# A change to a kernel

A Trainium2 kernel in raw Bass. Each change is traced through the code before it is run; then its result is given, and at the end why.

## The inputs

From the reference program:

~~~python
kernel_name = 'mk_xattn_ffn_d2_seqx_r4_c2a5bc'
~~~

The reference program's inputs, by name, type and shape:

~~~text
x: float32 [2, 1024, 256]
ctx_768: float32 [2, 77, 192]
mask_BxS2_bk0: bool [2, 77]
L0_xattn_ln_x_g: float32 [192]
L0_xattn_ln_x_b: float32 [192]
L0_xattn_ln_l_g: float32 [256]
L0_xattn_ln_l_b: float32 [256]
L0_xattn_qn_g: float32 [64]
L0_xattn_kn_g: float32 [64]
L0_xattn_Wq: float32 [256, 256]
L0_xattn_Wkv: float32 [512, 192]
L0_xattn_Wlkv: float32 [512, 256]
L0_xattn_Wo: float32 [256, 256]
L0_xattn_bo: float32 [256]
L0_ffn_W1: float32 [1024, 256]
L0_ffn_b1: float32 [1024]
L0_ffn_W2: float32 [256, 1024]
L0_ffn_b2: float32 [256]
L0_ffn_scale: float32 []
L1_xattn_Wq: float32 [256, 512]
L1_xattn_Wk: float32 [192, 512]
L1_xattn_Wv: float32 [192, 512]
L1_xattn_Wo: float32 [512, 256]
L1_xattn_bo: float32 [256]
L1_ffn_router_w: float32 [8, 256]
L1_ffn_w1: float32 [8, 256, 1024]
L1_ffn_b1: float32 [8, 1024]
L1_ffn_w2: float32 [8, 1024, 256]
L1_ffn_b2: float32 [8, 256]
~~~

## The kernel

This version passes the check below. Parts that the changes do not touch are left out, as marked.

~~~python
from contextlib import ExitStack
import concourse.bass as bass
from concourse import mybir
F32 = mybir.dt.float32
F32R = mybir.dt.float32r
BF16 = mybir.dt.bfloat16
I32 = mybir.dt.int32
U32 = mybir.dt.uint32
U8 = mybir.dt.uint8
ALU = mybir.AluOpType
ACT = mybir.ActivationFunctionType
AX = mybir.AxisListType
# ... lines 13 to 21 left out
SIZE = {F32: 4, F32R: 4, I32: 4, U32: 4, BF16: 2, U8: 1}
# ... lines 23 to 62 left out
def build(nc, A, out, y_dram):
    with ExitStack() as root:
# ... lines 65 to 67 left out
        bank = [ps[:, i, :] for i in range(8)]
        base = (nc.sbuf_base + 63) // 64 * 64
# ... lines 70 to 81 left out
        R0 = Arena(base)
# ... lines 83 to 106 left out
        gc = RP("gc", [SC, 2, DC])
        ctxT = RP("ctxT", [128, 2, SC + 1])
        qkn = RP("qkn", [128, 8, 4, 2, DH])
        kcn = RP("kcn", [SC, H0, 2, DH])
        qkr = [RP("qkr0", [128, 4, 256])]
        sq = [RP(f"sq{i}", [128, 256]) for i in range(2)]
        ssq = RP("ssq", [128, 3, 2, 16])
        ssc = RP("ssc", [SC, 3, H0])
        kc = RP("kc", [128, 82])
        RA = Arena(RP.at)
        wo_at = RA.at
        wo = [RA(f"wo{i}", [128, 2, D], F32R)[:, :, :] for i in range(2)]
        sqc = Arena(RA.at)("sqc", [SC, 256])
        OT = [[RA(f"OT{j}{i}", [128, D], F32R) for i in range(2)] for j in range(2)]
        qa_at = RA.at
        QA = RA("QA", [128, H0, S], F32R)
        QB = RA("QB", [65, H0, S], F32R)
        KA = RA("KA", [128, H0, NK], F32R)
        va_at = RA.at
        VA = [RA("VA0", [128, 9, H0, 65])]
        KB = RA("KB", [65, H0, NK], F32R)
        VA.append(RA("VA1", [128, 9, H0, 65]))
        gg = RA("gg", [128, 3])
        mrow = RA("mrow", [128, B, 80], U8)
        mcol8 = RA("mcol8", [SC, B], U8)
        mcol = RA("mcol", [SC, B])
        mx = RA("mx", [128, 2, 8], F32R)
        PT = [RA(f"PT{i}", [128, 512]) for i in range(4)]
        on_at = RA.at
        ON = [RA("ON0", [128, 8, D]), Arena(va_at)("ON1", [128, 8, D])]
        stage = Arena(on_at)
        wo_in, wv_in = (stage(n, [128, 2, D])[:, :, :] for n in ("wo_in", "wv_in"))
        wqk_in = stage("wqk_in", [128, 2, 512])[:, :, :]
        row0 = RA("row0", [128, D])
        rec = RA("rec", [128, 8])
        qkr.append(RA("qkr1", [128, 4, 256]))
        HALVES = [(wqk, wqk_in, slice(0, 256)), (wv, wv_in, slice(0, 256)), (wqk, wqk_in, slice(256, 512)), (wo, wo_in, slice(0, 256))]
        s2 = Arena(R0.at)
        w1 = s2("w1", [128, 2, FF])
        lrow = s2("lrow", [128, 16, D], F32R)
        w1e = [s2(f"w1e{i}", [128, 2, FF], F32R) for i in range(2)]
        b1c = s2("b1c", [128, 8])
        scl = s2("scl", [128, 1])
        htmp2 = s2("htmp2", [128, 512])
        assert s2.at <= wo_at
        s2 = Arena(qa_at)
        hT = [[s2(f"hT{j}{i}", [128, 8, 512], F32R) for i in range(2)] for j in range(2)]
        w2 = s2("w2", [128, 8, D])
        w2e = [s2(f"w2e{i}", [128, 8, D], F32R) for i in range(2)]
        htmp = [s2(f"htmp{i}", [128, 512]) for i in range(2)] + [htmp2]
        lsp = s2("lsp", [17, 512])
        rows17 = [t[0:17, :] for t in (tsp[1], lsp)]
        s3 = Arena(R0.at)
        wqT = s3("wqT", [128, 4, D])
        wkv = s3("wkv", [128, 2, 2, 512])
        wo1 = s3("wo1", [128, 4, D])
        cT = s3("cT", [128, 2, B, 80])
        KD = s3("KD", [128, B, 4, 2 * SC])
        sm = s3("sm", [128, 3, 3, 8])
        xf = s3("xf", [128, 2, 512])
        yr = s3("yr", [128, 4, D])
        WK = [s3(f"WK{i}", [128, B, 2, 616], F32R) for i in range(2)]
        assert s3.at <= qa_at
        s3 = Arena(qa_at)
        VW = [s3(f"VW{i}", [128, B, 5, D], F32R) for i in range(2)]
        VD = s3("VD", [128, 4 * 770])
        assert s3.at - 4 * (3080 - 2464) <= qa_at + 32768
        Pb = [s3(f"Pb{i}", [128, 640]) for i in range(3)]
        PT1 = [[s3(f"PTx{i}{j}", [128, 5, 128], F32R) for j in range(2)] for i in range(2)]
        wr_at = nc.sbuf_usable_end // 64 * 64 - 16384
        yr2 = s3("yr2", [128, 4, D])
        xf2 = s3("xf2", [128, 2, 512])
        assert s3.at <= wr_at
        sc_at = wr_at - 15 * 1024
        assert s3.at <= sc_at
        sC = Arena(sc_at)
        sc = sC("sc", [128, NT, NE])
        ss = sC("ss", [128, 2, NT])
        tri = sC("tri", [128, 2, 128], BF16)
        same = sC("same", [128, 128], BF16)
        ones = sC("ones", [128, 128])
        io = sC("io", [128, 128], I32)
        cj = sC("cj", [128, 10], I32)
        slots = sC("slots", [128, 128], BF16)
        vals = sC("vals", [128, NT, NE, 6], BF16)
        gres = sC("gres", [128, 2, 4, NE])
        rep = sC("rep", [128, 8, 8, B, NE])
        scT = sC("scT", [128, 1024])
        assert sC.at <= wr_at
        sW = Arena(wr_at)
        wr = [sW(f"wr{j}", [128, 2048]) for j in range(2)]
        scb = sc[:, :, :].rearrange("p (b t) e -> p b t e", b=B)
        s4 = Arena(R0.at)
        mk = s4("mk", [128, 2, 128])
        mkb = s4("mkb", [128, 3, NT, NE], BF16)
        cnd = s4("cnd", [128, 4], I32)
        cnt = s4("cnt", [128, 1])
        flag = s4("flag", [128, 1], BF16)
        pos = s4("pos", [128, NT, NE])
        place = s4("place", [128, NT, NE])
        blk = s4("blk", [128, NT, NE, 3])
        past = s4("past", [128, NT, NE])
        oh = [s4(f"oh{b}", [128, 8, 128], BF16) for b in range(B)]
        bv = [s4(f"bv{i}", [128, NT, 3, 5], BF16) for i in range(2)]
        idx = s4("idx", [128, NE, 5], U32)
        gate = s4("gate", [128, NE, 5])
        wh1 = [s4(f"wh1{k}", [128, 2048], F32R) for k in range(2)]
        wh2 = [[a(f"wh2{i}{k}", [128, 2048], F32R) for k in range(2)] for i, a in enumerate((s4, Arena(base)))]
        gt = [s4(f"gt{i}", [128, 5, D]) for i in range(2)]
        GT = [[s4(f"GT{i}{j}", [128, 2, 516], F32R) for j in range(2)] for i in range(2)]
        he = [s4(f"he{i}", [128, 8, 516], F32R) for i in range(2)]
        het = [s4(f"het{i}", [128, 516]) for i in range(2)]
        ye = [s4(f"ye{i}", [128, 5, D]) for i in range(2)]
        yT = s4("yT", [128, 2, 516])
        assert s4.at <= sc_at
        def normed_tile(r, i):
            return yr[:, i, :] if r < 3 else yr2[:, 2 * (r - 3) + i, :]
        def turned(r, k, i):
            return xf[:, k, 128 * i:128 * i + 128] if r < 3 else xf2[:, k, 256 * (r - 3) + 128 * i:256 * (r - 3) + 128 * i + 128]
        def turns(r):
            return 2 * r + 2 if r < 3 else r + 4
        yd = y_dram.rearrange("(t p) d -> p t d", p=128)
        od = out.rearrange("(t p) d -> p t d", p=128)
        d_x = [sem(f"d_x{g}") for g in range(4)]
        d_ln = sem("d_ln")
        d_wqk = sem("d_wqk")
        d_wv = sem("d_wv")
        d_ctx = sem("d_ctx")
        d_w = sem("d_w")
        d_rows = sem("d_rows")
        d_mrow = [sem(f"d_mrow{i}") for i in range(4)]
        d_f = sem("d_f")
        d_w2 = sem("d_w2")
        d_lrow = [sem(f"d_lrow{b}") for b in range(B)]
        d_kv = sem("d_kv")
        d_qo = sem("d_qo")
        d_rt = sem("d_rt")
        d_yd = sem("d_yd")
        d_out = sem("d_out")
        d_we = [sem(f"d_we{j}") for j in range(2)]
        d_gat = [[sem(f"d_gat{j}{c}") for c in range(2)] for j in range(2)]
        d_scat = sem("d_scat")
        g_init = sem("g_init")
        g_one = sem("g_one")
        g_st = sem("g_st")
        g_rstd = sem("g_rstd")
        g_row = sem("g_row")
        g_nmr = sem("g_nmr")
        g_wlo = sem("g_wlo")
        g_bo = sem("g_bo")
        g_rq = sem("g_rq")
        g_rc = sem("g_rc")
        g_kcn = sem("g_kcn")
        g_w1e = sem("g_w1e")
        g_hT = sem("g_hT")
        g_w2e = sem("g_w2e")
        g_zero = sem("g_zero")
        g_lz = sem("g_lz")
        g_kz = sem("g_kz")
        g_pb = sem("g_pb")
        g_con = sem("g_con")
        g_vals = sem("g_vals")
        g_gz = sem("g_gz")
        g_wh = sem("g_wh")
        p_xt = sem("p_xt")
        p_cT = sem("p_cT")
        p_kv = sem("p_kv")
        p_qk = sem("p_qk")
        p_v = sem("p_v")
        p_ht = sem("p_ht")
        p_kc = sem("p_kc")
        p_mx = sem("p_mx")
        p_oT = sem("p_oT")
        p_s = sem("p_s")
        p_pv = sem("p_pv")
        p_wo = sem("p_wo")
        p_le = sem("p_le")
        p_h = sem("p_h")
        p_y = sem("p_y")
# ... lines 286 to 312 left out
        v_con = sem("v_con")
# ... lines 314 to 328 left out
        v_rnd = sem("v_rnd")
# ... lines 330 to 372 left out
        def tensor_program(pe):
# ... lines 374 to 847 left out
            for n in range(10):
# ... lines 849 to 851 left out
                if n == 0:
                    pe.wait_ge(v_con, 2)
                pe.matmul(bank[6][:, 0:1], same[:, :], flag[:, :], start=True, stop=True).then_inc(p_sel, 1)
            pe.wait_ge(v_sel, 11)
            pe.wait_ge(g_con, 2)
# ... lines 857 to 987 left out
        def vector_program(v):
            made = {"st": 0}
            def step(op):
                op.then_inc(v_st, 1)
                made["st"] += 1
            def settle():
                v.wait_ge(v_st, made["st"])
            def norm(k, src, n0, n, P=128, twice=False):
# ... lines 996 to 1007 left out
                v.tensor_scalar(rs[0:P, n0:n0 + n], mv[0:P, n0:n0 + n, 1], scale, eps, ALU.mult, ALU.add).then_inc(v_var, 1)
                yield
            def centred(dst, src, i):
                return v.tensor_scalar(dst, src, mv[:, i, 0:1], rs[:, i:i + 1], ALU.subtract, ALU.mult)
# ... lines 1012 to 1039 left out
            def ctx(b):
# ... lines 1041 to 1043 left out
                step(v.tensor_scalar(zc, ctx0[:, b, :], mv[0:SC, 4 * b, 0:1], rs[0:SC, 4 * b:4 * b + 1], ALU.subtract, ALU.mult))
                settle()
                step(v.tensor_tensor(zc, zc, gc[:, 0, :], ALU.mult))
# ... lines 1047 to 1053 left out
                v.tensor_scalar(ssc[:, 1, :], ssc[:, 0, :], 1.0 / DH, 1e-16, ALU.mult, ALU.max).then_inc(v_mc, 1)
# ... lines 1055 to 1059 left out
                v.tensor_tensor(kcn[:, :, 0, :], bank[m][0:SC, 0:256].rearrange("p (h d) -> p h d", h=H0),
                                ssc[:, 2, :].unsqueeze(2).to_broadcast([SC, H0, DH]), ALU.mult).then_inc(v_kcn, 1)
                yield
            def proj(b, p, with_v):
                P = 2 * b + p
                def squares(i):
# ... lines 1066 to 1069 left out
                    v.tensor_scalar(ssq[:, 1, gi, c], ssq[:, 0, gi, c], 1.0 / DH, 1e-16, ALU.mult, ALU.max).then_inc(v_ms, 1)
                def normed(gi):
# ... lines 1072 to 1074 left out
                    v.tensor_tensor(qkn[:, 4 * gi:4 * gi + 4, :, :, :].rearrange("p t h a d -> p (t h) a d"),
                                    qkr[gi][:, :, :].rearrange("p t (h d) -> p (t h) d", d=DH).unsqueeze(2).to_broadcast([128, 16, 2, DH]),
                                    ssq[:, 2, gi, :].unsqueeze(2).unsqueeze(3).to_broadcast([128, 16, 2, DH]),
                                    ALU.mult).then_inc(v_qkn, 1)
# ... lines 1079 to 1090 left out
            def head(b, h, pick):
                H, n = 4 * b + h, 0
                for gi in range(2):
# ... lines 1094 to 1102 left out
                    v.scalar_tensor_tensor(KA[64:128, h, c], bank[m][64:128, :], gg[64:128, 2:3], f(KA[64:128, h, c]),
                                           ALU.mult, ALU.subtract).then_inc(v_ka, 1)
# ... lines 1105 to 1107 left out
                    v.tensor_scalar(kc[:, 80:81], bank[m][:, 0:1], gg[:, 2:3], None, ALU.mult).then_inc(v_kc, 1)
# ... lines 1109 to 1112 left out
                    v.tensor_scalar(kc[:, 0:SC], bank[m][:, 0:SC], gg[:, 2:3], None, ALU.mult).then_inc(v_kx, 1)
# ... lines 1114 to 1139 left out
            def attention(hi):
                b, h = HEADS[hi]
                def on(hf):
# ... lines 1143 to 1149 left out
                    v.tensor_tensor(ON[b][:, 4 * hf:4 * hf + 4, DH * h:DH * h + DH], res[:, :, 0:64],
                                    r_.unsqueeze(2).to_broadcast([128, 4, DH]), ALU.mult).then_inc(v_on, 1)
# ... lines 1152 to 1198 left out
            def w1_lora(b, pick):
                for n in range(4):
# ... lines 1201 to 1210 left out
                    v.scalar_tensor_tensor(tsp[1 - n % 2][:, :], bank[pick(n)], scl[:, 0:1], w1[:, k, 512 * a:512 * a + 512],
                                           ALU.mult, ALU.add).then_inc(v_we, 1)
                    yield
            def w2_lora(b, pairs):
                for k in range(2):
                    yield
                    j = pairs[k][0]
                    for r in range(4):
# ... lines 1219 to 1232 left out
                        op = v.scalar_tensor_tensor(tsp[r // 2][:, hc].rearrange("p (i a) -> p i a", i=4), pin, scl[:, 0:1],
                                                    w2[:, kt, :].rearrange("p (i a) -> p i a", i=4), ALU.mult, ALU.add)
# ... lines 1235 to 1293 left out
            def moments(n0, n):
# ... lines 1295 to 1299 left out
                v.tensor_scalar(nmr[:, n0:n0 + n], mv[:, n0:n0 + n, 0], -1.0, None, ALU.mult)
                v.tensor_scalar(rs[:, n0:n0 + n], mv[:, n0:n0 + n, 1], 1.0, 1e-5, ALU.mult, ALU.add).then_inc(v_var, 1)
# ... lines 1302 to 1316 left out
                v.tensor_tensor(Pb[n % 3][:, 0:616].rearrange("p (u h s) -> p u h s", u=2, h=4), pin,
                                sv.unsqueeze(3).to_broadcast([128, 2, 4, SC]), ALU.subtract).then_inc(v_sub, 1)
            def normed(n):
                v.wait_ge(a_exp, 144 + n + 1)
                step(v.tensor_reduce(sm[:, n % 3, 1, :], Pb[n % 3][:, 0:616].rearrange("p (h s) -> p h s", h=H1), AX.X, ALU.add))
                settle()
                v.reciprocal(sm[:, n % 3, 2, :], sm[:, n % 3, 1, :]).then_inc(v_rec, 1)
            def product(n):
                v.wait_ge(p_pv, 144 + n + 1)
                if n % 4 == 0:
                    v.wait_ge(a_z, n // 4 + 1)
                v.tensor_tensor(x[:, n, :], bank[1 + n % 2][:, 0:256], x[:, n, :], ALU.add).then_inc(v_x1, 1)
                v.wait_ge(v_x1, n + 1)
                step(v.bn_stats(stats[:, n, :], x[:, n, :]))
            def attention1(g):
                if g == 0:
                    scores(0)
                    scores(1)
                    yield
                    normed(0)
                    normed(1)
                    yield
                src = ps[:, 6:8, :].rearrange("p u n -> p (u n)")[:, 0:640].rearrange("p (c n) -> p c n", c=5)
                for t in range(4):
                    n = 4 * g + t
                    if n + 2 < NT:
                        scores(n + 2)
                    yield
                    v.wait_ge(a_pT, n + 1)
                    v.tensor_tensor(PT1[n % 2][1][:, :, :], src, f(PT1[n % 2][0][:, :, :]), ALU.subtract).then_inc(v_pT, 1)
                    yield
                    if n:
                        product(n - 1)
                        yield
                    if n + 2 < NT:
                        normed(n + 2)
                    yield
                if g == 3:
                    product(NT - 1)
            def route_norm(r):
                t0, n = ROUTE[r]
                moments(t0, n)
                yield
                v.wait_ge(g_rstd, NORM["r", r])
                if 0 < r < 3:
                    v.wait_ge(p_rT, 2 * r)
                    v.wait_ge(d_yd, 16 * r)
                for i in range(1, n, 2):
                    op = centred(normed_tile(r, i), x[:, t0 + i, :], t0 + i)
                    if i == n - 1:
                        op.then_inc(v_z, 1)
                    yield
                if n == 2:
                    yield
            def route_pick(r, lb):
                t0, n = ROUTE[r]
                yield from idle(3)
                ts = slice(t0, t0 + n)
                lv = bank[lb][:, 0:8 * n].rearrange("p (t e) -> p t e", t=n)
                ls, s4_ = lg[:, ts, :], sc[:, ts, :]
                wide = ss[:, 0, ts].unsqueeze(2).to_broadcast([128, n, NE])
                v.wait_ge(p_rl, r + 1)
                step(v.tensor_reduce(ss[:, 0, ts], lv, AX.X, ALU.max))
                settle()
                v.tensor_tensor(ls, lv, wide, ALU.subtract).then_inc(v_lg, 1)
                yield
                v.wait_ge(a_el, r + 1)
                step(v.tensor_reduce(ss[:, 1, ts], ls, AX.X, ALU.add))
                settle()
                step(v.reciprocal(ss[:, 0, ts], ss[:, 1, ts]))
                settle()
                v.tensor_tensor(s4_, ls, wide, ALU.mult).then_inc(v_sc, 1)
                v.wait_ge(v_sc, r + 1)
                v.tensor_copy(rep[:, t0 % 8:t0 % 8 + n, :, t0 // 8, :],
                              s4_.unsqueeze(2).to_broadcast([128, n, 8, NE])).then_inc(v_rep, 1)
                yield
            def constants():
                yield
                v.wait_ge(g_con, 3)
                step(v.tensor_scalar(io[:, :], io[:, :], 15, None, ALU.bitwise_and))
                settle()
                step(v.tensor_scalar(same[:, :], io[:, :], 0, None, ALU.is_equal))
                settle()
                v.memset(same[0:16, :], 0.0).then_inc(v_con, 1)
                yield
                v.wait_ge(g_con, 5)
                step(v.tensor_scalar(io[:, 0:10], io[:, 0:10], 4, None, ALU.logical_shift_right))
                settle()
                v.tensor_tensor(cj[:, :], io[:, 0:10], io[:, 10:20], ALU.logical_shift_left).then_inc(v_con, 1)
                yield
            drain(moments_x(0), centre(0), moments_x(1), split(0), centre(1))
            v.wait_ge(d_w, 160)
            v.scalar_tensor_tensor(gg[:, 2:3], gg[:, 0:1], DH ** -0.5, gg[:, 1:2], ALU.mult, ALU.mult)
            step(v.tensor_copy(mcol[:, :], mcol8[:, :]))
            settle()
            v.tensor_scalar(mcol[:, :], mcol[:, :], 1.0, -NEG, ALU.subtract, ALU.mult)
            v.tensor_scalar(mrow[:, :, 0:SC], mrow[:, :, 0:SC], 0, None, ALU.is_equal)
            v.memset(mrow[:, :, SC:80], 1)
            v.memset(kc[:, :], 0.0).then_inc(v_init, 1)
            made["ctx_bank"] = 0
            drain(moments_c(0))
            p_, h_, c_ = proj(0, 0, False), head(0, 0, lambda n: (6, 7, 2, 3, 4)[n]), ctx(0)
            steps(p_, 2)
            drain(split(1))
            steps(c_, 1)
            steps(p_, 6)
            steps(c_, 2)
            steps(p_, 1)
            steps(c_, 1)
            steps(h_, 1)
            steps(p_, 1)
            drain(p_, h_, c_)
            for qt in range(4):
                max_tile(0, qt, 3 * (qt % 2))
            drain(head(0, 1, lambda n: 3 + n % 2))
            made["unit"] = 0
            made["ctx_bank"] = 3
            beside = [spaced(proj(0, 1, False), head(0, 2, side)), both(moments_x(2), spaced(head(0, 3, side)), centre(2), moments_x(3), centre(3), moments_c(1), split(2),
                           spaced(split(3)), spaced(ctx(1))),
                      spaced(proj(1, 0, True), head(1, 0, side)),
                      both(spaced(head(1, 1, side)), idle(5), outputs(0, range(4), side)),
                      spaced(proj(1, 1, False), head(1, 2, side)),
                      both(spaced(head(1, 3, side)), outputs(0, range(4, 8), side)),
                      spaced(lnf(0, side), lnf(1, side)),
                      both(spaced(w1_lora(0, side)), idle(6), outputs(1, range(4), side))]
            for hi in range(8):
                merge(attention(hi), (beside[hi], SIDE_RATE[hi]))
                drain(beside[hi])
            two = lambda n: n % 2
            sd, wl, ln_ = outputs(1, range(4, 8), lambda n: 2 * n), both(idle(4), w2_lora(0, ((3, 4), (0, 1)))), both(idle(1), lnf_moments(2), idle(6), lnf_centre(2))
            merge(ffn1(0), (sd, 1.2), (wl, 1.0), (ln_, 1.0))
            merge(ffn1(1), (sd, 1.2), (wl, 1.0), (ln_, 1.0))
            drain(sd, wl, ln_)
            sd = both(lnf_low(2, two), w1_lora(1, two), lnf(3, two))
            merge(ffn2(0, (5, 6)), (sd, 1.3))
            merge(ffn2(1, (5, 6)), (sd, 1.3))
            drain(sd)
            sd, ns_ = w2_lora(1, ((0, 1), (2, 3))), both(idle(4), norm_n(0), idle(2), norm_n(1))
            merge(ffn1(2), (sd, 0.5), (ns_, 1.0))
            merge(ffn1(3), (sd, 0.5))
            drain(sd)
            q_ = lambda n: (0, 3)[n % 2]
            sd = keys_values(q_)
            merge(ffn2(2, (5, 6)), (sd, 1.0))
            sd, ns_ = both(sd, queries(0, q_)), both(idle(2), norm_n(2))
            vw_ = values_out((1, 2))
            merge(ffn2(3, (5, 6)), (sd, 1.8), (vw_, 0.8), (ns_, 1.0))
            drain(sd, vw_, norm_n(3))
            sd, cs_ = queries(1, q_), constants()
            merge(attention1(0), (sd, 0.6), (cs_, 0.5))
            drain(sd, cs_)
            for g in range(1, 3):
                qs = queries(g + 1, q_)
                rs_ = both(idle(6 if g == 1 else 3), route_norm(g - 1), idle(3 if g == 1 else 6), route_pick(g - 1, 0))
                merge(attention1(g), (qs, 0.6), (rs_, 1.0))
                drain(qs, rs_)
            rs_ = both(idle(3), route_norm(2), idle(8), route_pick(2, 0))
            merge(attention1(3), (rs_, 1.0), (both(idle(12), route_norm(3)), 1.0))
            last_routes(rs_, route_norm(4), route_pick(3, 7), route_pick(4, 6))
            P_, E_, C_, Q_ = (cnd[:, i:i + 1] for i in range(4))
            v.wait_ge(a_scT, 3)
            v.wait_ge(p_repT, 3)
            v.tensor_copy(C_, cj[:, 0:1])
            step(v.memset(P_, 0))
            settle()
            for n in range(10):
                step(v.tensor_scalar(rep[:, :, :, :, :].rearrange("p a r b e -> p (a r b e)"), scT[:, :], C_.bitcast(F32), 0.0,
# ... lines 1484 to 1498 stand in the diff
            def per_expert(ap):
                return ap.rearrange("p (b e) -> p b e", b=B).unsqueeze(2).to_broadcast([128, B, 8, NE])
            need = mk[:, 1, 0:16]
            posf = pos[:, :, :].rearrange("p t e -> p (t e)")
            v.tensor_scalar(mk[:, 0, 0:16], ident[:, 0:16], C_.bitcast(F32), None, ALU.mult).then_inc(v_sel, 1)
            v.wait_ge(p_sel, 10 + 1)
            v.tensor_tensor(bte(mkb[:, 1]), scb, per_expert(bank[6][:, 0:16]), ALU.is_equal).then_inc(v_sel, 1)
            v.tensor_tensor(bte(mkb[:, 0]), scb, per_expert(bank[6][:, 0:16]), ALU.is_gt).then_inc(v_sel, 1)
            v.wait_ge(p_sel, 11 + 2)
            step(v.tensor_scalar(need, bank[4][:, 0:16], -1.0, float(CAP), ALU.mult, ALU.add))
            settle()
            step(v.tensor_tensor(bte(mkb[:, 2]), bank[5][:, 0:128].rearrange("p (b t e) -> p b t e", b=B, e=NE),
                                 per_expert(need), ALU.is_lt))
            settle()
            step(v.tensor_tensor(mkb[:, 2], mkb[:, 2], mkb[:, 1], ALU.mult))
            settle()
            v.tensor_tensor(mkb[:, 2], mkb[:, 2], mkb[:, 0], ALU.add).then_inc(v_sel, 1)
            v.wait_ge(p_sel, 11 + 3)
            step(v.scalar_tensor_tensor(posf, bank[5][:, 0:128], 1.0, mkb[:, 2].rearrange("p t e -> p (t e)"), ALU.add, ALU.mult))
            settle()
            v.tensor_scalar(posf, posf, 1.0, None, ALU.subtract).then_inc(v_sel, 1)
            v.wait_ge(v_sel, 11 + 4)
            v.tensor_scalar(blk[:, :, :, 2], pos[:, :, :], 255.5, None, ALU.is_ge)
            step(v.tensor_scalar(past[:, :, :], pos[:, :, :], 127.5, None, ALU.is_ge))
            settle()
            v.tensor_tensor(blk[:, :, :, 1], past[:, :, :], blk[:, :, :, 2], ALU.subtract)
            v.tensor_scalar(blk[:, :, :, 0], past[:, :, :], -1.0, 1.0, ALU.mult, ALU.add)
            step(v.scalar_tensor_tensor(place[:, :, :], past[:, :, :], -128.0, pos[:, :, :], ALU.mult, ALU.add))
            settle()
            for b in range(B):
                ts = slice(8 * b, 8 * b + 8)
                op = v.scalar_tensor_tensor(place[:, ts, :], blk[:, ts, :, 2], b - 128.0, place[:, ts, :], ALU.mult, ALU.add)
            step(op)
            settle()
            v.wait_ge(g_con, 6)
            v.wait_ge(g_vals, 5)
            def index(ex, after=7):
                if ex >= 2:
                    v.wait_ge(p_ix, 2 * (ex - 2) + 2)
                v.tensor_tensor(bv[ex % 2][:, :, :, :], vals[:, :, ex, 0:5].unsqueeze(2).to_broadcast([128, NT, 3, 5]),
                                blk[:, :, ex, :].unsqueeze(3).to_broadcast([128, NT, 3, 5]), ALU.mult)
                for b in range(B):
                    ts = slice(8 * b, 8 * b + 8)
                    if ex:
                        v.wait_ge(p_ix, 2 * (ex - 1) + b + 1)
                    v.tensor_tensor(oh[b][:, :, :], slots[:, :].unsqueeze(1).to_broadcast([128, 8, 128]),
                                    place[:, ts, ex].unsqueeze(2).to_broadcast([128, 8, 128]), ALU.is_equal).then_inc(v_oh, 1)
                    yield
                yield from idle(after)
                v.wait_ge(p_ix, 2 * ex + 2)
                w_ = bank[2][:, 0:30].rearrange("p (b s v) -> p b s v", b=B, s=3)
                to_i, to_g = (a_[:, ex, 0:4].rearrange("p (b s) -> p b s", b=B) for a_ in (idx, gate))
                with nc.allow_low_precision(reason="small integers"):
                    v.tensor_reduce(to_i, w_[:, :, 0:2, 0:2], AX.X, ALU.add)
                    v.tensor_reduce(idx[0:2, ex, 4:5], w_[0:2, :, 2, 0:2], AX.XY, ALU.add)
                v.tensor_reduce(to_g, w_[:, :, 0:2, 2:5], AX.X, ALU.add)
                v.tensor_reduce(gate[0:2, ex, 4:5], w_[0:2, :, 2, 2:5], AX.XY, ALU.add).then_inc(v_idx, 1)
                yield
            def gathered(ex):
                gT = GT[ex % 2]
                for n in range(4):
                    c, k = divmod(n, 2)
                    w_ = 258 if c == 0 else 256
                    cs = slice(258 * c, 258 * c + w_)
                    v.wait_ge(a_gT, 4 * ex + n + 1)
                    v.tensor_tensor(gT[1][:, k, cs], bank[2 + k][:, 0:w_], f(gT[0][:, k, cs]), ALU.subtract).then_inc(v_gT, 1)
                    yield
            def rows_out(ex, banks):
                if ex >= 2 and banks[0][0] == 6:
                    v.wait_ge(d_scat, 80 * (ex - 1))
                v.wait_ge(v_idx, ex + 1)
                for n, (b_, ss_) in enumerate(banks):
                    v.wait_ge(p_yT, 3 * ex + {6: 1, 7: 2, 0: 3}[b_])
                    for i, s in enumerate(ss_):
                        M = COLS[s][1]
                        v.tensor_scalar(ye[ex % 2][0:M, s, :], bank[b_][0:M, 256 * i:256 * i + 256], gate[0:M, ex, s:s + 1], None,
                                        ALU.mult).then_inc(v_ye, 1)
            drain(index(0), gathered(0))
            second = index(1, 4)
            for _ in range(5):
                next(second)
            for ex in range(NE):
                side_ = both(gathered(ex + 1) if ex + 1 < NE else idle(0), index(ex + 2) if ex + 2 < NE else idle(0))
                for m in range(8):
                    if ex and m == 1:
                        rows_out(ex - 1, ((0, (2, 3)),))
                    if m % 4 == 3:
                        v.wait_ge(a_g, 32 + 8 * ex + m + 1)
                        step(v.tensor_copy(he[0][:, m, :], het[m % 2][:, :]))
                        settle()
                    else:
                        v.wait_ge(a_he, 6 * ex + (1, 2, 3, 0, 4, 5, 6, 0)[m])
                    v.tensor_tensor(he[1][:, m, :], het[m % 2][:, :], f(he[0][:, m, :]), ALU.subtract).then_inc(v_he, 1)
                    next(second, None)
                for n_ in range(4):
                    next(side_, None)
                    next(side_, None)
                    if n_ == 0 and ex + 1 < NE:
                        v.wait_ge(a_wh, 2 + 6 * ex + 1)
                        v.tensor_tensor(wh1[1][:, 0:1024], wr[0][:, 0:1024], f(wh1[0][:, 0:1024]), ALU.subtract).then_inc(v_wh, 1)
                    if n_ == 2:
                        rows_out(ex, ((6, (0, 1)), (7, (4,))))
                    next(side_, None)
                    next(side_, None)
                drain(side_)
                if ex + 1 < NE:
                    w2n, c = wh2[(ex + 1) % 2], slice(1024, 2048)
                    v.wait_ge(a_wh, 2 + 6 * ex + 6)
                    v.tensor_tensor(w2n[1][:, c], wr[1][:, c], f(w2n[0][:, c]), ALU.subtract).then_inc(v_wh, 1)
            rows_out(NE - 1, ((0, (2, 3)),))
        def scalar_program(a):
            made = {"unit": 0}
            def side(n):
                return (3, 7 if made["unit"] < 9 else 6)[n % 2]
            def copy(dst, src, scale=1.0):
                return a.activation(dst, src, ACT.Copy, scale=scale)
            def ln(g, pick):
                for k in range(2):
# ... lines 1617 to 1976 left out
        def gpsimd_program(g_):
            made = {"st": 0}
            def step(op):
                op.then_inc(g_st, 1)
                made["st"] += 1
            def settle():
                g_.wait_ge(g_st, made["st"])
# ... lines 1984 to 1992 left out
                                 row2[:, :].unsqueeze(1).to_broadcast([128, 4, D]), ALU.add).then_inc(g_row, 1)
            def root_q(P, i):
                gi, c = i // 2, slice(8 * (i % 2), 8 * (i % 2) + 8)
                g_.wait_ge(v_ms, 8 * P + 2 * i + 2)
                g_.tensor_tensor(ssq[:, 2, gi, c], ssq[:, 1, gi, c], half[:, 0:8], ALU.pow).then_inc(g_rq, 1)
            def proj(P):
                for i in range(4):
                    root_q(P, i)
            def root_c(b):
                g_.wait_ge(v_mc, b + 1)
                g_.tensor_tensor(ssc[:, 2, :], ssc[:, 1, :], half[0:SC, 0:4], ALU.pow).then_inc(g_rc, 1)
            def twice_kc(b):
                g_.wait_ge(v_kcn, b + 1)
                if b:
                    g_.wait_ge(p_kc, 4)
                g_.tensor_copy(kcn[:, :, 1, :], kcn[:, :, 0, :]).then_inc(g_kcn, 1)
            def lnf(g):
                if g != 2:
                    factors(("lnf", g), 4 * g, 4)
                g_.wait_ge(v_z, 4 + g + 1)
                add_row(g)
            def w1_lora(b):
                for n in range(4):
                    k, c = n // 2, slice(512 * (n % 2), 512 * (n % 2) + 512)
                    g_.wait_ge(a_we, 4 * b + n + 1)
                    g_.tensor_tensor(w1e[1][:, k, c], tsp[1 - n % 2][:, :], f(w1e[0][:, k, c]), ALU.subtract).then_inc(g_w1e, 1)
            def w2_lora(b):
                for k in range(2):
                    yield
                    for r in (1, 3):
                        w_ = slice(2 * r + k - 2, 2 * r + k + 1, 2)
                        g_.wait_ge(a_w2e, 4 * b + 2 * k + r // 2 + 1)
                        g_.tensor_tensor(w2e[1][:, w_, :], tsp[r // 2][:, :].rearrange("p (r n) -> p r n", r=2), f(w2e[0][:, w_, :]),
                                         ALU.subtract).then_inc(g_w2e, 1)
                        yield
            def ffn1(g):
                H = hT[g % 2]
                for m in range(8):
                    if m % 2:
                        if m in ROUND_V[g]:
                            g_.wait_ge(v_hh, rounded(True, g, m))
                        else:
                            g_.wait_ge(a_hT, rounded(False, g, m))
                        g_.tensor_tensor(H[1][:, m, :], htmp[m % 3][:, :], f(H[0][:, m, :]), ALU.subtract).then_inc(g_hT, 1)
                    yield
            def both_factors(k, n0, n):
                factors(k, n0, n)
                g_.wait_ge(g_rstd, NORM[k])
                g_.tensor_tensor(nmr[:, n0:n0 + n], nmr[:, n0:n0 + n], rs[:, n0:n0 + n], ALU.mult).then_inc(g_nmr, 1)
            def norm_n(g):
                both_factors(("n", g), 4 * g, 4)
                yield
            def normed(n):
                pbh = Pb[n % 3][:, 0:616].rearrange("p (h s) -> p h s", h=H1)
                g_.wait_ge(v_rec, n + 1)
                g_.tensor_tensor(pbh, pbh, sm[:, n % 3, 2, :].unsqueeze(2).to_broadcast([128, H1, SC]), ALU.mult).then_inc(g_pb, 1)
            def attention1(g):
                if g == 0:
                    yield
                    normed(0)
                    normed(1)
                    yield
                for t in range(4):
                    n = 4 * g + t
                    yield
                    yield
                    if n:
                        yield
                    if n + 2 < NT:
                        normed(n + 2)
                    yield
            def constants():
                step(g_.memset(tri[:, :, :], 1.0))
                settle()
                g_.affine_select(out=tri[:, 0, :], in_=tri[:, 0, :], compare_op=ALU.is_ge, fill=0.0, base=-1, pattern=[[1, 128]],
                                 channel_multiplier=-1).then_inc(g_con, 1)
                g_.memset(ones[:, :], 1.0).then_inc(g_con, 1)
                yield
                g_.iota(io[:, :], [[1, 128]], base=128, channel_multiplier=-1).then_inc(g_con, 1)
                yield
                g_.wait_ge(v_con, 1)
                g_.iota(io[:, 0:10], [[0, 10]], base=0, channel_multiplier=1).then_inc(g_con, 1)
                g_.iota(io[:, 10:20], [[-3, 10]], base=27, channel_multiplier=0).then_inc(g_con, 1)
                yield
                g_.wait_ge(v_con, 2)
                step(g_.iota(io[:, :], [[1, 128]], base=0, channel_multiplier=0))
                settle()
                g_.tensor_copy(slots[:, :], io[:, :]).then_inc(g_con, 1)
                g_.wait_ge(g_con, 6)
                step(g_.iota(io[:, :], [[128, NT], [0, NE]], base=0, channel_multiplier=0))
                settle()
                step(g_.tensor_copy(vals[:, :, :, 0].rearrange("p t e -> p (t e)"), io[:, :]))
                settle()
                step(g_.iota(io[:, :], [[0, 128]], base=0, channel_multiplier=1))
                settle()
                step(g_.tensor_copy(vals[:, :, :, 1].rearrange("p t e -> p (t e)"), io[:, :]))
            def route_norm(r):
                both_factors(("r", r), *ROUTE[r])
                yield from idle(3)
            def route_pick(r):
                t0, n = ROUTE[r]
                yield from idle(4)
                ts = slice(t0, t0 + n)
                s4_, g0, g1 = sc[:, ts, :], gres[:, 0, 0:n], gres[:, 1, 0:n]
                g_.wait_ge(v_sc, r + 1)
                step(g_.tensor_copy(vals[:, ts, :, 2], s4_))
                settle()
                step(g_.tensor_tensor(g0, s4_, vals[:, ts, :, 2], ALU.subtract))
                settle()
                step(g_.tensor_copy(vals[:, ts, :, 3], g0))
                settle()
                step(g_.tensor_tensor(g1, g0, vals[:, ts, :, 3], ALU.subtract))
                settle()
                g_.tensor_copy(vals[:, ts, :, 4], g1).then_inc(g_vals, 1)
                yield
            def gather(ex):
                g_.wait_ge(v_idx, ex + 1)
                for c, ss_ in ((0, (0, 1, 4)), (1, (2, 3))):
                    for s in ss_:
                        M = COLS[s][1]
                        g_.indirect_dma_start(gt[ex % 2][0:M, s, :], None, y_dram,
                                              bass.IndirectOffsetOnAxis(ap=idx[0:M, ex, s:s + 1], axis=0)).then_inc(d_gat[ex % 2][c], 16)
            g_.memset(one[:, SC:128], 0.0).then_inc(g_one, 1)
            g_.wait_ge(g_one, 1)
            g_.memset(one[:, 0:SC], 1.0).then_inc(g_one, 1)
            g_.wait_ge(g_one, 2)
            g_.memset(ident[:, :], 0.0).then_inc(g_init, 1)
            g_.wait_ge(g_init, 1)
            g_.affine_select(out=ident[:, :], in_=ident[:, :], compare_op=ALU.not_equal, fill=1.0, base=0, pattern=[[-1, 128]],
                             channel_multiplier=1).then_inc(g_init, 1)
            g_.memset(half[:, :], -0.5).then_inc(g_init, 1)
            g_.wait_ge(g_init, 3)
            g_.memset(f(KB[64:65, :, :]), -1.0).then_inc(g_init, 1)
            g_.wait_ge(g_init, 4)
            for va in VA:
                g_.memset(va[:, :, :, 64:65], 1.0).then_inc(g_init, 1)
            g_.wait_ge(g_init, 3)
            def lower_weights(i):
                w_, w_in, c = HALVES[i]
                g_.wait_ge(a_whi, i + 1)
                g_.tensor_tensor(w_[1][:, :, c], w_in[:, :, c], f(w_[0][:, :, c]), ALU.subtract).then_inc(g_wlo, 1)
            factors(("ln", 0), 0, 4)
            g_.wait_ge(v_z, 1)
            lower_weights(0)
            factors(("ln", 1), 4, 4)
            factors(("ctx", 0), 0, 1, SC)
            for i in range(3):
                root_q(0, i)
            root_c(0)
            root_q(0, 3)
            twice_kc(0)
            g_.wait_ge(v_ka, 2)
            lower_weights(1)
            lower_weights(2)
            lower_weights(3)
            proj(1)
            for g in (2, 3):
                factors(("ln", g), 4 * g, 4)
            factors(("ctx", 1), 4, 1, SC)
            root_c(1)
            twice_kc(1)
            proj(2)
            g_.wait_ge(d_w, 160)
            g_.wait_ge(v_qkn, 6)
            add_bias(0)
            add_bias(1)
            proj(3)
            g_.wait_ge(v_qkn, 8)
            add_bias(2)
            add_bias(3)
            g_.wait_ge(p_qk, 32)
            g_.wait_ge(v_kcn, 2)
# ... lines 2165 to 2219 left out
            for j, w_ in enumerate((wh1, wh2[0])):
                for i in range(4):
                    c = slice(512 * i, 512 * i + 512)
                    g_.wait_ge(v_rnd, 4 * j + i + 1)
# ... lines 2224 to 2415 left out
~~~

## The check

Each version is built for the chip and then run in the instruction-level simulator with its race detector on. The run must end, and the outputs must be finite and agree with the reference within bounds. A version can fail by a data race, a semaphore race, a deadlock, NaN or inf, wrong values, a read of memory that it has not written, or a refusal by the build. The simulator fills memory that was never written with NaN and refuses most reads of bytes that still belong to an earlier tile. The race detector takes semaphore waits and drains, with what follows from them, as order. Queue order serves between TensorE's matmuls and transposes, except in the row-tile case below; on another engine it does not order a compute instruction's write after an earlier compute instruction's read, whatever the distance. It also counts as data races, when nothing orders them, two engines on one PSUM bank and 32-partition quadrant, reads included; two matmuls from different row tiles of one tiling mode into one bank and quadrant; and two Pool instructions in which different Q7 cores both read or both write the same 16 partitions, the cores being counted from each operand's start partition. A wait on an engine's compute instruction covers its earlier compute instructions. Most reads of SBUF or PSUM bytes last written under another tensor's name are refused, padding included.

## Change 1, to the kernel above

~~~diff
--- before.py
+++ after.py
@@ -1484,15 +1484,11 @@
                                      ALU.is_ge, ALU.add, accum_out=cnt[:, :]))
                 settle()
                 v.tensor_scalar(flag[:, :], cnt[:, :], CAP - 0.5, None, ALU.is_ge).then_inc(v_sel, 1)
-                if n:
-                    step(v.tensor_tensor(P_, P_, E_, ALU.bitwise_or))
-                    settle()
-                if n < 9:
-                    v.tensor_tensor(Q_, P_, cj[:, n + 1:n + 2], ALU.bitwise_or)
+                step(v.tensor_tensor(Q_, C_, cj[:, n:n + 1], ALU.bitwise_xor))
+                settle()
                 v.wait_ge(p_sel, n + 1)
-                step(v.tensor_scalar(E_, bank[6][:, 0:1], float(1 << (27 - 3 * n)), None, ALU.mult))
-                settle()
-                v.tensor_tensor(C_, Q_ if n < 9 else P_, E_, ALU.bitwise_or).then_inc(v_rnd, 1)
+                v.scalar_tensor_tensor(C_, bank[6][:, 0:1].bitcast(I32), 27 - 3 * n, Q_, ALU.logical_shift_left,
+                                       ALU.bitwise_xor).then_inc(v_rnd, 1)
                 v.wait_ge(v_rnd, n + 1)
             def bte(ap):
                 return ap.rearrange("p (b t) e -> p b t e", b=B)
~~~

### Trace

1. The diff has one hunk, inside `for n in range(10)` of the vector program.
 - Removed: the `P_ |= E_` update with its settle, and `Q_ = P_ | cj[n+1]`.
 - Added: `Q_ = C_ ^ cj[:, n:n+1]`, stepped and settled.
 - Removed: `E_ = bank[6][:, 0:1] * 2^(27-3n)`, with its settle.
 - Replaced: `C_ = Q_ | E_` becomes a `scalar_tensor_tensor` on `bank[6][:, 0:1].bitcast(I32)`, shifted left by `27 - 3 * n` and XORed with `Q_`; it still increments `v_rnd`.
 Touched: `cnd` columns P, E, C, Q, `cj`, PSUM bank 6, semaphores `v_st`, `v_rnd`.

2. What the loop computes. `io` starts as 128 + column − partition; after `bitwise_and` 15 and `is_equal` 0, `same[p, m]` is 1 where m ≡ p mod 16, and `v.memset(same[0:16, :], 0.0)` drops group 0. The iotas give `cj[p, n] = (p >> 4) << (27 - 3n)`. Group j therefore tests digit j, and bank 6 receives the number of passing groups among 1 to 7: the next three-bit digit, as a float from 0.0 to 7.0. The old multiply turned that float into an int32 through the output conversion.

3. Ordering of the new Q write. Does `Q_` overwrite bytes still being read? Its earlier reader is the previous trip's C instruction, which increments `v_rnd`, and `v.wait_ge(v_rnd, n + 1)` precedes the next trip. The read of C by the compare was settled before. The new Q read follows its own `settle()`. No race here.

4. Bank 6. The read comes after `v.wait_ge(p_sel, n + 1)`, and the next flag increment follows the `v_rnd` wait, so the next matmul is behind this read through `v_sel`, on the visible lines; the PE wait lines in its loop are left out. `v_rnd` still rises ten times, so gpsimd waits on it keep their counts. Removing E and P removes only `v_st` steps, which `made["st"]` counts itself.

5. Legality. One tensor input is PSUM and one SBUF, both starting at partition 0, 4 bytes wide. The Trainium skill's page on DVE scalar operands and raw-bit mode says bit-vector mode passes raw bits and that shifts are exact on the 32-bit lane. Both ops are bit operations, the integer immediate is of the kind that `logical_shift_right` by 4 already uses. No illegal operand is seen.

6. Does a bitcast give the digit? No: the PSUM word is an fp32 pattern. 1.0 is 0x3F800000 and 7.0 is 0x40E00000, whose lowest set bit is 21. At n = 0 the shift is 27, so every set bit leaves the word and the result is 0. The same happens at shifts 24 down to 12 (n = 1 to 5) for 7.0. The digit of the first trips is lost. This follows from raw-bit mode as stated in step 5.

7. Is the next candidate still formed? Old C carried `cj[n+1]` in Q. New C is C ^ `cj[n]` ^ digit; nothing prints an XOR with `cj[n+1]`. Trip 0: C = cj0, Q = 0, C becomes 0. Trip 1: every group tests 0, which all positive softmax scores meet, so bank 6 is 7.0; Q = cj1 and C = cj1. Trip 2 tests j<<24, tiny floats, all pass again; C = cj1 ^ cj2. So even a true integer digit would not save the search: trip 1 onward does not test P | cj[n].

8. Late trips, with all flags set. n = 6, shift 9: 0xC0000000; C is negative and everything passes. n = 7, shift 6: 0x38000000. n = 8, shift 3: 0x07000000. n = 9, shift 0: 0x40E00000. Group 0, with cj = 0, ends at 0xBFE00000, which is −1.75. Could another group reach NaN? Bit 30 is set at n = 6 and cleared at n = 9, so the last exponent is never all ones. Before trip 9, all ones needs j = 0 in bits 24 to 26 but j ≥ 4 in bit 23, which excludes it. `ident[:, 0:16] * C` then stays finite.

9. Downstream, the threshold is −1.75 from partitions 0 to 15. `is_gt` marks every token, `is_equal` none, and positions run in token order. The first tokens are taken instead of the top-scoring ones. `blk` and `place` still yield finite indices; row 1 of the extra block adds two tokens' indices, about 257 + 1280, still inside 2048 rows. Gathers stay in bounds, and no waiting count changes.

10. Weighing: the lost digit and the missing `cj[n+1]` are both certain on every schedule, and each alone breaks the threshold. Races, deadlock and NaN closed above. The forecast is finite but wrong outputs, from a wrong expert selection.

Verdict before the run: it gives wrong values (chance of passing: 2 in 100).

### Result

The version produced NaN or inf.

~~~text
NonfiniteError: cnd_172 has 16 nan elements, 12.5%
~~~

## Why change 1 failed

Another version passed the same check. Against the failing version (the hunks that bear on the fault; 2 others are left out):

~~~diff
--- before.py
+++ after.py
@@ -187,6 +187,7 @@
         ones = sC("ones", [128, 128])
         io = sC("io", [128, 128], I32)
         cj = sC("cj", [128, 10], I32)
+        dj = sC("dj", [128, 10], I32)
         slots = sC("slots", [128, 128], BF16)
         vals = sC("vals", [128, NT, NE, 6], BF16)
         gres = sC("gres", [128, 2, 4, NE])
@@ -1397,12 +1398,18 @@
                 settle()
                 step(v.tensor_scalar(same[:, :], io[:, :], 0, None, ALU.is_equal))
                 settle()
-                v.memset(same[0:16, :], 0.0).then_inc(v_con, 1)
-                yield
-                v.wait_ge(g_con, 5)
+                v.tensor_scalar(same[0:16, :], same[0:16, :], float(1 << 23), None, ALU.mult).then_inc(v_con, 1)
+                yield
+                v.wait_ge(g_con, 7)
                 step(v.tensor_scalar(io[:, 0:10], io[:, 0:10], 4, None, ALU.logical_shift_right))
                 settle()
-                v.tensor_tensor(cj[:, :], io[:, 0:10], io[:, 10:20], ALU.logical_shift_left).then_inc(v_con, 1)
+                step(v.tensor_tensor(cj[:, :], io[:, 0:10], io[:, 10:20], ALU.logical_shift_left))
+                settle()
+                v.tensor_tensor(dj[:, 0:9], cj[:, 0:9], cj[:, 1:10], ALU.bitwise_xor)
+                v.tensor_copy(dj[:, 9:10], cj[:, 9:10])
+                step(v.tensor_tensor(io[:, 20:23], io[:, 20:23], io[:, 23:26], ALU.logical_shift_left))
+                settle()
+                v.tensor_tensor(dj[:, 7:10], dj[:, 7:10], io[:, 20:23], ALU.bitwise_xor).then_inc(v_con, 1)
                 yield
             drain(moments_x(0), centre(0), moments_x(1), split(0), centre(1))
             v.wait_ge(d_w, 160)
@@ -1473,18 +1480,17 @@
             rs_ = both(idle(3), route_norm(2), idle(8), route_pick(2, 0))
             merge(attention1(3), (rs_, 1.0), (both(idle(12), route_norm(3)), 1.0))
             last_routes(rs_, route_norm(4), route_pick(3, 7), route_pick(4, 6))
-            P_, E_, C_, Q_ = (cnd[:, i:i + 1] for i in range(4))
+            C_, Q_ = (cnd[:, i:i + 1] for i in range(2))
             v.wait_ge(a_scT, 3)
             v.wait_ge(p_repT, 3)
-            v.tensor_copy(C_, cj[:, 0:1])
-            step(v.memset(P_, 0))
+            step(v.tensor_copy(C_, cj[:, 0:1]))
             settle()
             for n in range(10):
                 step(v.tensor_scalar(rep[:, :, :, :, :].rearrange("p a r b e -> p (a r b e)"), scT[:, :], C_.bitcast(F32), 0.0,
                                      ALU.is_ge, ALU.add, accum_out=cnt[:, :]))
                 settle()
                 v.tensor_scalar(flag[:, :], cnt[:, :], CAP - 0.5, None, ALU.is_ge).then_inc(v_sel, 1)
-                step(v.tensor_tensor(Q_, C_, cj[:, n:n + 1], ALU.bitwise_xor))
+                step(v.tensor_tensor(Q_, C_, dj[:, n:n + 1], ALU.bitwise_xor))
                 settle()
                 v.wait_ge(p_sel, n + 1)
                 v.scalar_tensor_tensor(C_, bank[6][:, 0:1].bitcast(I32), 27 - 3 * n, Q_, ALU.logical_shift_left,
@@ -2069,12 +2075,14 @@
                 g_.wait_ge(v_con, 1)
                 g_.iota(io[:, 0:10], [[0, 10]], base=0, channel_multiplier=1).then_inc(g_con, 1)
                 g_.iota(io[:, 10:20], [[-3, 10]], base=27, channel_multiplier=0).then_inc(g_con, 1)
+                g_.iota(io[:, 20:23], [[0, 3]], base=0x4B, channel_multiplier=0).then_inc(g_con, 1)
+                g_.iota(io[:, 23:26], [[-3, 3]], base=30, channel_multiplier=0).then_inc(g_con, 1)
                 yield
                 g_.wait_ge(v_con, 2)
                 step(g_.iota(io[:, :], [[1, 128]], base=0, channel_multiplier=0))
                 settle()
                 g_.tensor_copy(slots[:, :], io[:, :]).then_inc(g_con, 1)
-                g_.wait_ge(g_con, 6)
+                g_.wait_ge(g_con, 8)
                 step(g_.iota(io[:, :], [[128, NT], [0, NE]], base=0, channel_multiplier=0))
                 settle()
                 step(g_.tensor_copy(vals[:, :, :, 0].rearrange("p t e -> p (t e)"), io[:, :]))
~~~

The rule comes from the code and a skill page. In raw-bit mode, `bank[6][:, 0:1].bitcast(I32)` shifts the fp32 pattern of the count, not the digit.

Take every count as 7.0, or 0x40E00000, whose lowest set bit is 21. Shifts 27 down to 12 then give 0. After n = 5, C holds only j at bits 24, 21, 18, 15 and 12. At n = 6, shift 9 gives 0xC0000000. C is now negative, so every group passes at n = 7, where shift 6 gives 0x38000000.

C is then 0xF8000000 with j in bits 26–24 and again in 23–21. For j = 7 the exponent is all ones and the mantissa nonzero: NaN. Partitions 112 to 127 hold it: 16 of 128, 12.5%. The next `C_.bitcast(F32)` compare reads them, likely the read reported.

The repair scales `same[0:16, :]` by 2^23, so the count's pattern is 0x4B00000d, with the digit d in its low bits. `dj` cancels the surviving 0x4B bits at n = 7, 8 and 9, and puts `cj[n+1]` into the next candidate. This cures the search. A chip would be harmed too: by the code it selects with a wrong threshold, whether or not NaN is flagged (not run).

The trace in hindsight. Step 8 went wrong. It asked "Could another group reach NaN?" and answered "all ones needs j = 0 in bits 24 to 26". That describes C after 0x07000000 has been XORed in at n = 8. The state between, after n = 7, was skipped. There 0xC0000000 ^ 0x38000000 already fills bits 30 to 27, and the surviving `cj` terms let j = 7 fill 26 to 23. Writing out C for j = 7 after each trip, from the step's own numbers, would have shown it.

The later numbers fall with it. If a NaN compare is false, group 7 fails at n = 8, the count is 6.0, the shifted word is 0x06000000, and group 0 ends at 0xBEE00000, or −0.4375, not −1.75 (not run). Step 10's "NaN closed above" repeats the error, and step 9's wrong selection is never reached under the check.

Steps 6 and 7 stand: the lost digit and the missing `cj[n+1]` are real. The passing version has neither.

To carry over. When a change shifts and XORs the raw bits of a float into a word that is later compared as fp32, write out that word after every trip for the extreme lane values, and test its exponent field for all ones each time.
